# A change to a kernel

A Trainium2 kernel in raw Bass. Each change is traced through the code before it is run; then its result is given, and at the end why.

## The inputs

The reference program's inputs, by name, type and shape:

~~~text
x: float32 [32, 32, 128]
ctx_1024: float32 [32, 257, 128]
L0_xattn_wq: float32 [128, 128]
L0_xattn_bq: float32 [128]
L0_xattn_wk: float32 [128, 128]
L0_xattn_bk: float32 [128]
L0_xattn_wv: float32 [128, 128]
L0_xattn_bv: float32 [128]
L0_xattn_wo: float32 [128, 128]
L0_xattn_bo: float32 [128]
L0_attn_WA: float32 [128, 128]
L0_attn_WB: float32 [128, 128]
L0_attn_WAf: float32 [128, 128]
L0_attn_WBf: float32 [128, 128]
L0_attn_w1: float32 [1, 128]
L0_attn_w2: float32 [1, 128]
L0_attn_b: float32 [1]
L0_attn_Wc: float32 [1, 128]
L0_ffn_gate_kernel: float32 [128, 8]
L0_ffn_w0: float32 [8, 128, 512]
L0_ffn_w1: float32 [8, 128, 512]
L0_ffn_wo: float32 [8, 512, 128]
~~~

## The kernel

This version passes the check below. Parts that the changes do not touch are left out, as marked.

~~~python
from contextlib import ExitStack
import concourse.bass as bass
from concourse import mybir
F32 = mybir.dt.float32
F32R = mybir.dt.float32r
BF16 = mybir.dt.bfloat16
F16 = mybir.dt.float16
I32 = mybir.dt.int32
U32 = mybir.dt.uint32
ALU = mybir.AluOpType
ACT = mybir.ActivationFunctionType
AX = mybir.AxisListType
B, SQ, D = 32, 32, 128
SKV = 257
KEYS = 256
H, HD = 16, 8
G, J = 4, 4
TOK = B * SQ
NT = TOK // 128
BPT = 128 // SQ
E, F, FC = 8, 512, 4
HALF = TOK // 2
HT = NT // 2
TOPK = 2
SLOT_TILES = (TOPK * TOK + E * 127) // 128
SLOT_BUFS = 6
Y_BUFS = 4
LATE = 2
STORED = SLOT_TILES - LATE
TABLE_ROWS = TOPK * TOK
ROW = D + 2
EPS = 1e-5
Q_SCALE = float(HD) ** -0.5
# ... lines 34 to 40 stand in the diff
LATE_TILES = (4, 8)
def build(nc, x, ctx_keys, ctx_last, weights, mix_back, vectors, rows, gate, w01, wo, out):
    with ExitStack() as stack:
        def sb(name, shape, dt=F32):
            return stack.enter_context(nc.sbuf_tensor(name, shape, dt))
        def sem(name):
            return stack.enter_context(nc.semaphore(name))
        x_tok = sb("x_tok", [128, NT, D])
# ... lines 49 to 99 left out
        top_at = sb("top_at", [128, NT, 8], U32)
        top_d = sb("top_d", [128, NT])
        pick = sb("pick", [128, TOPK, NT, E])
        chosen = sb("chosen", [128, NT, E], BF16)
        before = sb("before", [128, 128], BF16)
# ... lines 105 to 107 left out
        tile_no = sb("tile_no", [128, SLOT_TILES])
        square = sb("square", [128, E, E])
        n_tiles = sb("n_tiles", [128, E])
        first_tile = sb("first_tile", [128, E])
        end_tile = sb("end_tile", [128, E])
        pick_rank = sb("pick_rank", [128, TOPK, NT, E])
        rank_of = sb("rank_of", [128, TOPK, NT])
        rank_at = sb("rank_at", [128, TOPK, NT], U32)
# ... lines 116 to 129 stand in the diff
        tile_after = sb("tile_after", [1, SLOT_TILES, E])
        tile_expert_f = sb("tile_expert_f", [1, SLOT_TILES])
        tile_expert = sb("tile_expert", [1, SLOT_TILES], I32)
        rows_tok = sb("rows_tok", [128, NT, TOPK, ROW])
        empty_row = sb("empty_row", [128, ROW])
        w01_sb = sb("w01_sb", [128, E, 2, F])
        wo_sb = sb("wo_sb", [128, E, FC, D])
        table_loader = sb("table_loader", [128, 1])
        slot_sb = [sb(f"slot_sb{n}", [128, ROW]) for n in range(SLOT_BUFS)]
        slot_meta = sb("slot_meta", [128, SLOT_TILES, 2])
        slot_ft = [sb(f"slot_ft{n}", [128, 128]) for n in range(2)]
        silu_sb = [sb(f"silu_sb{n}", [128, F]) for n in range(2)]
# ... lines 142 to 148 left out
        late_at = [z_ft[:, 0:TOK].rearrange("p (t r) -> p t r", r=128), sb("late_at1", [128, NT, 128])[:]]
# ... lines 150 to 153 left out
        bank = [stack.enter_context(nc.psum_tensor(f"bank{n}", [128, 512], F32)) for n in range(8)]
        s_bank = bank[0:4]
        pt_bank = bank[4:6]
        kv_bank = bank[6]
        o_bank = bank[7]
        x_in = [sem(f"x_in{n}") for n in range(2)]
        w_in, vec_in, row_in, gate_in, last_in = (
            sem(n) for n in ("w_in", "vec_in", "row_in", "gate_in", "last_in"))
        ctx_in = [sem(f"ctx_in{n}") for n in range(CTX_BUFS)]
        expert_in, table_stored = sem("expert_in"), sem("table_stored")
        slot_in = [sem(f"slot_in{n}") for n in range(SLOT_BUFS)]
        y_stored = [sem(f"y_stored{n}") for n in range(Y_BUFS)]
        plane_in = [sem(f"plane_in{n}") for n in range(2 * TOPK)]
        planes_added, sum_ready, out_done = sem("planes_added"), sem("sum_ready"), sem("out_done")
        kv_done, kv_ready, kv_bias_ready, k_last_ready, qbd_ready = (
            sem(n) for n in ("kv_done", "kv_ready", "kv_bias_ready", "k_last_ready", "qbd_ready"))
        scores_done, max_ready, probs_ready, pt_done, pt0_ready, pt1_ready = (
            sem(n) for n in ("scores_done", "max_ready", "probs_ready", "pt_done", "pt0_ready", "pt1_ready"))
        last_kept, pv_done, o_masked_ready, o_half_ready, o_added = (
            sem(n) for n in ("last_kept", "pv_done", "o_masked_ready", "o_half_ready", "o_added"))
        masks_ready, scales_ready, scale_rows_ready, spread_done, spread_read, att_ready = (
            sem(n) for n in ("masks_ready", "scales_ready", "scale_rows_ready", "spread_done", "spread_read", "att_ready"))
        slot_turned, slot_ft_ready, gate_half_done, up_half_done, silu_ready, hid_ready = (
            sem(n) for n in ("slot_turned", "slot_ft_ready", "gate_half_done", "up_half_done",
                             "silu_ready", "hid_ready"))
        meta_kept = sem("meta_kept")
        token_no_ready, zero_ready, planes_cleared, late_at_ready, late_spread = (
            sem(n) for n in ("token_no_ready", "zero_ready", "planes_cleared", "late_at_ready", "late_spread"))
        gate_w_ready, up_w_ready, y_done, y_ready = (
            sem(n) for n in ("gate_w_ready", "up_w_ready", "y_done", "y_ready"))
        pool_step, dve_step = sem("pool_step"), sem("dve_step")
        consts_ready, xbo_ready, blocks_ready = (
            sem(n) for n in ("consts_ready", "xbo_ready", "blocks_ready"))
        ctx_first_in = sem("ctx_first_in")
        head_var, head_shift, late_normed, head_turned, head_ft_ready, head_q_done, head_q_ready = (
            sem(n) for n in ("head_var", "head_shift", "late_normed", "head_turned", "head_ft_ready", "head_q_done", "head_q_ready"))
        head_normed = [sem(f"head_normed{n}") for n in range(2)]
        late_ft_ready, late_q_ready, first_q_ready = sem("late_ft_ready"), sem("late_q_ready"), sem("first_q_ready")
        var_ready = sem("var_ready")
        shift_ready, rstd_ready = sem("shift_ready"), sem("rstd_ready")
        normed, norm_turned, norm_ft_ready, z_ready, edges_ready = (
            [sem(f"{name}{g}") for g in range(len(GROUPS))]
            for name in ("normed", "norm_turned", "norm_ft_ready", "z_ready", "edges_ready"))
        kl_done, kl_ready, wo_done = sem("kl_done"), sem("kl_ready"), sem("wo_done")
        mix_in, mix_ready, vectors_done, mixed_done, gamma_ready, u_x1_ready = (
            sem(n) for n in ("mix_in", "mix_ready", "vectors_done", "mixed_done", "gamma_ready", "u_x1_ready"))
        last_rows_ready = sem("last_rows_ready")
        logits_done, top_ready, top_w_ready, chosen_ready, ranks_done = (
            sem(n) for n in ("logits_done", "top_ready", "top_w_ready", "chosen_ready", "ranks_done"))
        empty_ready, twin_ready, tile_expert_ready, x2_ready = (
# ... lines 204 to 211 stand in the diff
        def half(n):
            return slice(n * HALF, (n + 1) * HALF)
        def half_tiles(n):
            return slice(n * HT, (n + 1) * HT)
        def group(g):
            return range(*GROUPS[g])
        def group_tiles(g):
            return slice(*GROUPS[g])
# ... lines 220 to 225 left out
        wo_bank, mixed_bank = (bank[6], bank[3], bank[2]), (bank[5], bank[6], bank[7])
        turn1_bank, turn2_bank = (bank[0], bank[1], bank[4]), (bank[3], bank[0], bank[1])
        logits_bank = (bank[2], bank[3], bank[0])
        ranks = bank[7][:, 192:192 + NT * E]
# ... lines 230 to 240 left out
        def slot_loads(s):
            return 16 * (s // SLOT_BUFS + 1)
        @block.sync
        def _(sp):
# ... lines 245 to 265 left out
            for c in range(TOPK):
                sp.dma_start(planes[TOK * c:TOK * (c + 1), :].rearrange("(p t) d -> p t d", t=NT),
                             zero_rows[:].unsqueeze(1).to_broadcast([128, NT, D])).then_inc(planes_cleared, 16)
            for g in range(len(GROUPS)):
                for c in range(TOPK):
# ... lines 271 to 274 left out
                    sp.dma_start(table[TOK * c + tokens.start:TOK * c + tokens.stop, :].rearrange("(t p) r -> p t r", p=128),
                                 rows_tok[:, group_tiles(g), c, :]).then_inc(table_stored, 16)
# ... lines 277 to 289 left out
        def _(pool):
            steps = [0]
            def own(ins):
                steps[0] += 1
                ins.then_inc(pool_step, 1)
                pool.wait_ge(pool_step, steps[0])
            def inverse_roots(nth):
                for g in range(len(GROUPS)):
                    t = group_tiles(g)
                    pool.wait_ge(var_ready, len(GROUPS) * (nth - 1) + g + 1)
                    if g < len(GROUPS) - 1:
                        own(pool.tensor_tensor(rstd[:, t], var_eps[:, t], minus_half[:, t], ALU.pow))
                        pool.tensor_tensor(shift[:, t], minus_mean[:, t], rstd[:, t], ALU.mult).then_inc(shift_ready, 1)
                    else:
                        pool.tensor_tensor(rstd[:, t], var_eps[:, t], minus_half[:, t], ALU.pow).then_inc(rstd_ready, 1)
            def head_inverse_roots(n):
                pool.wait_ge(head_var, n + 1)
                t = slice(*HEAD_GROUPS[n])
                if n >= 2:
                    own(pool.tensor_tensor(rstd[:, t], var_eps[:, t], minus_half[:, t], ALU.pow))
                else:
                    own(pool.tensor_tensor(rstd[:, t], var_eps[:, t], minus_half[:, t], ALU.pow))
                    pool.tensor_tensor(shift[:, t], minus_mean[:, t], rstd[:, t], ALU.mult).then_inc(head_shift, 1)
            def late_normalise(i):
                pool.tensor_scalar(norm_tok[:, i, :], x_tok[:, i, :], mean_var[:, i, 0:1], rstd[:, i:i + 1],
                                   ALU.subtract, ALU.mult).then_inc(late_normed, 1)
            own(pool.memset(minus_half[:], -0.5))
            own(pool.memset(ident[:], 0.0))
            pool.affine_select(out=ident[:], in_=ident[:], compare_op=ALU.not_equal, fill=1.0, base=0,
                               pattern=[[-1, 128]], channel_multiplier=1).then_inc(consts_ready, 1)
            own(pool.memset(head_block[:], 1.0))
            own(pool.affine_select(out=head_block[:], in_=head_block[:], compare_op=ALU.is_ge, fill=0.0,
                                   base=0, pattern=[[-HD, H]], channel_multiplier=1))
            pool.affine_select(out=head_block[:], in_=head_block[:], compare_op=ALU.is_ge, fill=0.0,
                               base=HD - 1, pattern=[[HD, H]], channel_multiplier=-1).then_inc(blocks_ready, 1)
            head_inverse_roots(0)
            head_inverse_roots(1)
            def expert_constants():
                own(pool.memset(head_rows[:], 1.0))
                own(pool.affine_select(out=head_rows[:], in_=head_rows[:], compare_op=ALU.is_ge, fill=0.0,
                                       base=0, pattern=[[-SQ, J], [0, HD]], channel_multiplier=1))
                pool.affine_select(out=head_rows[:], in_=head_rows[:], compare_op=ALU.is_ge, fill=0.0,
                                   base=SQ - 1, pattern=[[SQ, J], [0, HD]], channel_multiplier=-1).then_inc(blocks_ready, 1)
                pool.iota(expert_no[:], [[1, E]], base=0, channel_multiplier=0,
                          allow_small_or_imprecise_dtypes=True).then_inc(consts_ready, 1)
                pool.memset(zero_rows[:], 0.0).then_inc(zero_ready, 1)
                own(pool.memset(empty_row[:], 0.0))
                pool.memset(empty_row[:, D + 1:ROW], float(TOPK * TOK)).then_inc(empty_ready, 1)
                pool.iota(rows_tok[:, :, :, D + 1], [[1, NT], [TOK, TOPK]], base=0, channel_multiplier=NT,
                          allow_small_or_imprecise_dtypes=True).then_inc(consts_ready, 1)
                pool.iota(token_no[:], [[1, NT], [NT, 128]], base=0, channel_multiplier=0,
                          allow_small_or_imprecise_dtypes=True).then_inc(token_no_ready, 1)
                pool.iota(tile_starts[:], [[128, E]], base=0, channel_multiplier=0,
                          allow_small_or_imprecise_dtypes=True).then_inc(consts_ready, 1)
                pool.iota(tile_no[:], [[1, SLOT_TILES]], base=0, channel_multiplier=0,
                          allow_small_or_imprecise_dtypes=True).then_inc(consts_ready, 1)
                pool.iota(row_back[:], [[-TOK, TOPK], [-128, NT]], base=TABLE_ROWS, channel_multiplier=-1,
# ... lines 347 to 354 stand in the diff
                own(pool.memset(before[:], 1.0))
                own(pool.memset(expert_before[:], 1.0))
                pool.affine_select(out=before[:], in_=before[:], compare_op=ALU.is_gt, fill=0.0, base=0,
                                   pattern=[[1, 128]], channel_multiplier=-1).then_inc(consts_ready, 1)
                pool.affine_select(out=expert_before[:], in_=expert_before[:], compare_op=ALU.is_gt, fill=0.0,
                                   base=0, pattern=[[1, E], [-1, E]], channel_multiplier=0).then_inc(consts_ready, 1)
            def mix_constants(m):
# ... lines 362 to 365 left out
                elif m == 1:
# ... lines 367 to 371 left out
            def residual(i):
                pool.wait_ge(row_in, 16)
                pool.wait_ge(x_in[min(i, 1)], 16)
                pool.tensor_tensor(x1_tok[:, i, :], x_tok[:, i, :], row_sb[:, 0, :], ALU.add).then_inc(xbo_ready, 1)
# ... lines 376 to 379 left out
            def queries(i):
# ... lines 381 to 387 left out
                pool.tensor_tensor(qbd_sb[i % 2][:],
                                   q_ft[:, tile(i)].rearrange("p (k q) -> p k q", q=SQ).unsqueeze(2).to_broadcast(shape),
                                   head_mask[:].unsqueeze(1).unsqueeze(3).to_broadcast(shape), ALU.mult
# ... lines 391 to 394 left out
            def add_heads(b):
                pool.wait_ge(o_masked_ready, b + 1)
                m, h = o_masked[b % 2], o_half[b % 2]
                pool.tensor_tensor(h[:], m[:, 0:2, :], m[:, 2:4, :], ALU.add).then_inc(o_half_ready, 1)
                pool.wait_ge(o_half_ready, b + 1)
                pool.tensor_tensor(o_ft[:, SQ * b:SQ * (b + 1)], h[:, 0, :], h[:, 1, :], ALU.add).then_inc(o_added, 1)
            def spread_scales(i):
# ... lines 402 to 406 left out
                pool.tensor_tensor(scale_rows[:, 0:parts, :, :, :].rearrange("p s k g q -> p (s k g) q"),
                                   scales[:, 0:parts, :].rearrange("p s n -> p (s n)").unsqueeze(2).to_broadcast(shape),
                                   query_ident[:].unsqueeze(1).to_broadcast(shape), ALU.mult).then_inc(scale_rows_ready, 1)
# ... lines 410 to 437 left out
            for g in range(len(GROUPS)):
                t = group_tiles(g)
                pool.wait_ge(normed[g], 1)
                pool.tensor_tensor(u_x1[:, t, :], norm_tok[:, t, :], x1_tok[:, t, :], ALU.add).then_inc(u_x1_ready, 1)
            inverse_roots(2)
            pool.wait_ge(normed[2], 2)
            for g in range(len(GROUPS)):
                t = group_tiles(g)
                pool.wait_ge(normed[g], 2)
                pool.tensor_copy(rows_tok[:, t, 1, 0:D], rows_tok[:, t, 0, 0:D]).then_inc(twin_ready, 1)
            def gather(s):
                pool.indirect_dma_start(slot_sb[s % SLOT_BUFS][:], None, table,
# ... lines 450 to 461 stand in the diff
            for s in range(STORED):
                pool.wait_ge(y_ready, s + 1)
                pool.indirect_dma_start(
                    planes, bass.IndirectOffsetOnAxis(y_row[s % Y_BUFS][:], 0), y_sb[s % Y_BUFS][:], None,
                    bounds_check=last_row, oob_is_err=False).then_inc(y_stored[s % Y_BUFS], 16)
                if s + SLOT_BUFS < SLOT_TILES:
                    pool.wait_ge(slot_turned, s + 1)
                    pool.wait_ge(meta_kept, s + 1)
                    gather(s + SLOT_BUFS)
            for n in range(2):
# ... lines 472 to 474 left out
                pool.tensor_tensor(planes_sb[1][:, t, :], planes_sb[0][:, t, :], planes_sb[1][:, t, :], ALU.add
                                   ).then_inc(planes_added, 1)
        @block.scalar
        def _(act):
            def normalise(nth, g, src, dst):
                act.wait_ge(shift_ready, 2 * (nth - 1) + g + 1)
                for t in group(g):
                    last = act.activation(dst[:, t, :], src[:, t, :], ACT.Identity, scale=rstd[:, t:t + 1],
                                          bias=shift[:, t:t + 1])
                last.then_inc(normed[g], 1)
            def shifted_features(g):
# ... lines 486 to 488 left out
                act.activation(z_batches(g)[:, :, 1:SQ], u[:, :, 1:SQ], ACT.Copy).then_inc(z_ready[g], 1)
                act.activation(end_ft[:, group_batches(g), SQ - 1:SQ], u[:, :, SQ - 1:SQ], ACT.Copy)
                act.activation(first_ft[:, group_batches(g), 0:1], u[:, :, 0:1], ACT.Copy).then_inc(edges_ready[g], 1)
            def gates(g):
                act.wait_ge(mixed_done, g + 1)
                columns = mixed_bank[g][:, 0:(D + 1) * len(group(g))].rearrange("p (t c) -> p t c", c=D + 1)[:, :, D]
                act.activation(gamma[:, group_tiles(g)], columns, ACT.Sigmoid, bias=vec_sb[:, V_B]).then_inc(gamma_ready, 1)
            def features(g):
                act.wait_ge(norm_turned[g], 2)
                act.activation(norm_ft[:, group_tokens(g)], turn2_bank[g][:, group_columns(g)], ACT.Copy
# ... lines 499 to 504 left out
            def head_normalise(n):
                act.wait_ge(head_shift, n + 1)
                for t in range(*HEAD_GROUPS[n]):
                    last = act.activation(norm_tok[:, t, :], x_tok[:, t, :], ACT.Identity, scale=rstd[:, t:t + 1],
                                          bias=shift[:, t:t + 1])
                last.then_inc(head_normed[n], 1)
            def head_features(n, src):
                act.wait_ge(head_turned, n + 1)
                t = slice(128 * HEAD_GROUPS[n][0], 128 * HEAD_GROUPS[n][1])
                act.activation(norm_ft[:, t], src, ACT.Copy).then_inc(head_ft_ready, 1)
# ... lines 515 to 519 left out
            act.activation(v_last[:], s_bank[0][:, B:2 * B], ACT.Copy).then_inc(kl_ready, 1)
            def softmax(b):
# ... lines 522 to 524 left out
                for g in range(G):
                    act.wait_ge(max_ready, G * b + g + 1)
                    act.activation(p_sb[b % 2][:, g, :], s_bank[g][:, 0:SKV], ACT.Exp, bias=neg_max[b % 2][:, g:g + 1],
                                   accum_out=sum_last[:, 0, b, g:g + 1]).then_inc(probs_ready, 1)
            def turned(b):
                for t in range(2):
# ... lines 531 to 533 left out
                    act.activation(pt_sb[b % 2][:, t, :], pt_bank[t][:], ACT.Copy).then_inc((pt0_ready, pt1_ready)[t], 1)
# ... lines 535 to 549 left out
            normalise(2, 0, x2_tok, rows_tok[:, :, 0, 0:D])
            gates(2)
            features(0)
            normalise(2, 1, x2_tok, rows_tok[:, :, 0, 0:D])
            features(1)
            for g in range(len(GROUPS)):
                act.wait_ge(top_ready, g + 1)
                for c in range(TOPK):
# ... lines 558 to 583 stand in the diff
        def _(pe):
            def keep_clock_up(products, free_bank):
                for _ in range(products):
                    pe.matmul(free_bank[:], ident[:], w_sb[:, 0:512], start=True, stop=True)
            def turn(nth, g, src, dst):
                pe.wait_ge(normed[g], nth)
                for n, t in enumerate(group(g)):
                    last = pe.transpose(dst[:, tile(n)], src[:, t, :], ident[:])
                last.then_inc(norm_turned[g], 1)
            def keep_warm(products):
                for _ in range(products):
                    pe.matmul(bank[3][:, 0:128], ident[:], ident[:], start=True, stop=True)
# ... lines 596 to 705 left out
            pe.wait_ge(consts_ready, 1)
# ... lines 707 to 738 left out
            keep_clock_up(1, bank[5])
# ... lines 740 to 748 left out
            rows = rows_tok[:, :, 0, 0:D]
            turn(2, 0, rows, turn2_bank[0])
            keep_clock_up(1, bank[4])
            logits(0)
            keep_clock_up(1, bank[4])
# ... lines 754 to 757 left out
            def keep_sum(n):
                pe.matmul(bank[(4, 6)[n]][:], ident[:], x2_tok[:, half_tiles(n), :].rearrange("p t d -> p (t d)"),
# ... lines 760 to 762 left out
            pe.wait_ge(consts_ready, 12)
            for t in range(NT):
                last = pe.matmul(bank[7][:, 128:128 + E], ones[:], chosen[:, t, :], start=(t == 0),
                                 stop=(t == NT - 1))
            last.then_inc(ranks_done, 1)
            pe.matmul(ranks, before[:], chosen[:].rearrange("p t e -> p (t e)"),
                      start=True, stop=False, skip_group_check=True)
            for t in range(1, NT):
                last = pe.matmul(ranks[:, t * E:NT * E], ones[:],
                                 chosen[:, 0:NT - t, :].rearrange("p t e -> p (t e)"),
                                 start=False, stop=(t == NT - 1), skip_group_check=True)
# ... lines 774 to 783 stand in the diff
                for n in range(TOPK * NT):
                    if n % NT == 0:
                        pe.wait_ge(at_slot_ready, n // NT + 1)
                    last = pe.matmul(bank[5][:, 0:SLOT_TILES], at_slot[:, n, :], row_in_tile[:, n, :],
                                     start=(n == 0), stop=(n == TOPK * NT - 1))
                last.then_inc(slot_row_done, 1)
            def turn_slots(s):
                pe.wait_ge(slot_in[s % SLOT_BUFS], slot_loads(s))
                if s >= 1:
                    pe.wait_ge(slot_ft_ready, s)
                pe.transpose(bank[7][:, 0:128], slot_sb[s % SLOT_BUFS][:, 0:D], ident[:]).then_inc(slot_turned, 1)
            def half_hidden(s, m):
                if m == 0:
                    pe.wait_ge(slot_ft_ready, s + 1)
                if s >= E:
                    pe.wait_ge((gate_w_ready, up_w_ready)[m], s - E + 1)
                if s >= 2:
                    pe.wait_ge((silu_ready, hid_ready)[m], s - 1)
                weights_now = w01_sb[:, s, m, :] if s < E else w01_now[s % 2][:, m, :]
                for c in range(FC):
                    last = pe.matmul(bank[2 * m + s % 2][:, tile(c)], weights_now[:, tile(c)], slot_ft[s % 2][:],
                                     start=True, stop=True)
                last.then_inc((gate_half_done, up_half_done)[m], 1)
            def project(s):
                pe.wait_ge(hid_ready, s + 1)
                if s >= 1:
                    pe.wait_ge(y_ready, s)
                for c in range(FC):
                    rows = wo_sb[:, s, c, :] if s < E else wo_sb[:, bass.ds(expert[s], 1), c, :].rearrange("p e d -> p (e d)")
                    last = pe.matmul(bank[5][:, 0:D], hid_ft[s % 2][:, c, :], rows,
                                     start=(c == 0), stop=(c == FC - 1))
                last.then_inc(y_done, 1)
            def spread_late(s):
                pe.wait_ge(late_at_ready, s - STORED + 1)
                pe.wait_ge(y_ready, s + 1)
                for n in range(2):
                    for t in range(HT):
                        last = pe.matmul(bank[(4, 6)[n]][:, tile(t)], late_at[s - STORED][:, HT * n + t, :],
                                         y_sb[s % Y_BUFS][:], start=False, stop=(s == SLOT_TILES - 1), skip_group_check=True)
                    last.then_inc(late_spread, 1)
            pe.wait_ge(expert_in, 32 * E)
            expert = {}
            def load_expert(s):
# ... lines 827 to 846 stand in the diff
            spread_late(SLOT_TILES - 1)
        @block.vector
        def _(dve):
            steps = [0]
            def own(ins):
                steps[0] += 1
                ins.then_inc(dve_step, 1)
                dve.wait_ge(dve_step, steps[0])
            def row_sums(g, src):
# ... lines 856 to 858 left out
                last.then_inc(dve_step, 1)
            def variances(g):
                dve.wait_ge(dve_step, steps[0])
                for t in group(g):
                    last = dve.bn_aggr(mean_var[:, t, :], stats[:, t, :])
                own(last)
                t = group_tiles(g)
                if g < len(GROUPS) - 1:
                    dve.tensor_scalar(minus_mean[:, t], mean_var[:, t, 0], -1.0, None, ALU.mult)
                dve.tensor_scalar(var_eps[:, t], mean_var[:, t, 1], EPS, None, ALU.add).then_inc(var_ready, 1)
            def normalise(nth, src, dst):
                dve.wait_ge(rstd_ready, nth)
                for t in group(2):
                    last = dve.tensor_scalar(dst[:, t, :], src[:, t, :], mean_var[:, t, 0:1],
                                             rstd[:, t:t + 1], ALU.subtract, ALU.mult)
# ... lines 874 to 884 left out
            def head_statistics(n):
# ... lines 886 to 896 left out
                dve.tensor_scalar(var_eps[:, t], mean_var[:, t, 1], EPS, None, ALU.add).then_inc(head_var, 1)
            def first_queries(batches):
# ... lines 899 to 902 left out
                for k in batches:
                    dve.scalar_tensor_tensor(
                        out=qbd_sb[0][:, k, :, :], in0=pt_bank[1][:, SQ * k:SQ * (k + 1)].unsqueeze(1).to_broadcast(shape),
                        scalar=vec_sb[:, V_BQ], in1=scaled_mask[:].unsqueeze(2).to_broadcast(shape),
                        op0=ALU.add, op1=ALU.mult).then_inc(first_q_ready, 1)
# ... lines 908 to 913 left out
            dve.tensor_scalar(kv_bias[:, 0, :], kv_bias[:, 0, :], vec_sb[:, V_BK], None, ALU.add).then_inc(kv_bias_ready, 1)
# ... lines 915 to 919 left out
            dve.wait_ge(consts_ready, 1)
# ... lines 921 to 923 left out
            dve.tensor_scalar(scaled_mask[:], head_mask[:], Q_SCALE, None, ALU.mult).then_inc(masks_ready, 1)
# ... lines 925 to 934 left out
            def keys_values(b):
# ... lines 936 to 938 left out
                dve.tensor_tensor(kv_sb[b % KV_BUFS][:, :, 0:KEYS], kv_bank[:].rearrange("p (s k) -> p s k", s=2), kv_bias[:],
                                  ALU.add).then_inc(kv_ready, 1)
            def take_output(b):
# ... lines 942 to 953 left out
                dve.tensor_tensor(o_masked[b % 2][:], o_bank[:, 0:128].rearrange("p (j q) -> p j q", q=SQ),
                                  head_mask[:].unsqueeze(2).to_broadcast(shape), ALU.mult).then_inc(o_masked_ready, 1)
# ... lines 956 to 970 left out
            def scale_keys(i):
                dve.wait_ge(o_added, BPT * (i + 1))
                dve.tensor_tensor(keys_part[:], o_bank[:, 128:256], o_ft[:, tile(i)], ALU.mult).then_inc(spread_read, 1)
            def finish_tile(i):
                dve.wait_ge(spread_read, i + 1)
                dve.scalar_tensor_tensor(out=att_ft[:, tile(i)], in0=last_part[:], scalar=vec_sb[:, V_BV],
                                         in1=keys_part[:], op0=ALU.add, op1=ALU.add).then_inc(att_ready, 1)
            def spread_last():
# ... lines 979 to 981 left out
                dve.tensor_tensor(scale_rows[:, 1, :, :, :].rearrange("p k g q -> p (k g) q"),
                                  scales[:, 1, :].unsqueeze(2).to_broadcast(shape),
                                  query_ident[:].unsqueeze(1).to_broadcast(shape), ALU.mult).then_inc(last_rows_ready, 1)
# ... lines 985 to 1000 left out
            for b in range(B + 2):
# ... lines 1002 to 1012 left out
                if b == B:
                    add_residual(0)
                    dve.wait_ge(vectors_done, 1)
                    dve.tensor_copy(mix_sb[:, :, D], bank[6][:, 384:386]).then_inc(mix_ready, 1)
# ... lines 1017 to 1038 left out
            def best(g):
# ... lines 1040 to 1042 left out
                own(last)
                dve.tensor_tensor(top_d[:, group_tiles(g)], top[:, group_tiles(g), 0], top[:, group_tiles(g), 1],
                                  ALU.subtract).then_inc(top_ready, 1)
            def best_at(g):
                for n, t in enumerate(group(g)):
                    last = dve.max_index(top_at[:, t, :], top[:, t, :], logits(g)[:, n, :])
# ... lines 1049 to 1054 left out
            normalise(2, x2_tok, rows_tok[:, :, 0, 0:D])
# ... lines 1056 to 1060 left out
            own(best_at(2))
            dve.wait_ge(consts_ready, 12)
            te = [128, NT, E]
            for c in range(TOPK):
                last = dve.tensor_tensor(pick[:, c, :, :], expert_no[:].unsqueeze(1).to_broadcast(te),
                                         top_at[:, :, c:c + 1].to_broadcast(te), ALU.is_equal)
            own(last)
            dve.tensor_tensor(chosen[:], pick[:, 0, :, :], pick[:, 1, :, :], ALU.add).then_inc(chosen_ready, 1)
            ee = [128, E, E]
            cte = [128, TOPK, NT, E]
            def later(ins):
                steps[0] += 1
                ins.then_inc(dve_step, 1)
# ... lines 1074 to 1084 stand in the diff
            ranked = later(dve.tensor_reduce(rank_of[:], pick_rank[:], AX.X, ALU.add))
            dve.wait_ge(dve_step, counted)
            squared = later(dve.tensor_tensor(square[:], n_tiles[:].unsqueeze(1).to_broadcast(ee), expert_before[:], ALU.mult))
            dve.wait_ge(dve_step, ranked)
            ranked = later(dve.tensor_copy(rank_at[:], rank_of[:]))
            dve.wait_ge(dve_step, squared)
            placed = later(dve.tensor_reduce(first_tile[:], square[:], AX.X, ALU.add))
# ... lines 1092 to 1123 stand in the diff
            se = [1, SLOT_TILES, E]
            own(dve.scalar_tensor_tensor(out=end_tile[:], in0=first_tile[:], scalar=float(E), in1=n_tiles[:],
                                         op0=ALU.add, op1=ALU.add))
            own(dve.tensor_tensor(tile_after[:], tile_no[0:1, 0:SLOT_TILES].unsqueeze(2).to_broadcast(se),
                                  end_tile[0:1, :].unsqueeze(1).to_broadcast(se), ALU.is_ge))
            own(dve.tensor_reduce(tile_expert_f[:], tile_after[:], AX.X, ALU.add))
            dve.tensor_scalar(tile_expert[:], tile_expert_f[:], float(E - 1), None, ALU.min
                              ).then_inc(tile_expert_ready, 1)
            def keep_meta(s):
                dve.wait_ge(slot_in[s % SLOT_BUFS], slot_loads(s))
                dve.tensor_copy(slot_meta[:, s, :], slot_sb[s % SLOT_BUFS][:, D:ROW]).then_inc(meta_kept, 1)
# ... lines 1135 to 1139 left out
            def place_late(s):
                n = s - STORED
                dve.wait_ge(meta_kept, s + 1)
                own(dve.tensor_scalar(late_token[n][:], slot_meta[:, s, 1:2], float(TOK), -float(TOK), ALU.is_ge, ALU.mult))
                own(dve.tensor_tensor(late_token[n][:], late_token[n][:], slot_meta[:, s, 1:2], ALU.add))
                dve.wait_ge(token_no_ready, 1)
                dve.wait_ge(slot_ft_ready, EARLY)
                dve.tensor_scalar(late_at[n], token_no[:], late_token[n][:], None, ALU.is_equal).then_inc(late_at_ready, 1)
            def weigh_output(s):
                dve.wait_ge(y_done, s + 1)
                dve.wait_ge(meta_kept, s + 1)
                if s >= Y_BUFS:
                    dve.wait_ge(y_stored[s % Y_BUFS], y_stores(s - Y_BUFS))
                if s < STORED:
                    dve.tensor_copy(y_row[s % Y_BUFS][:], slot_meta[:, s, 1:2])
                dve.tensor_scalar(y_sb[s % Y_BUFS][:], bank[5][:, 0:D], slot_meta[:, s, 0:1], None,
                                  ALU.mult).then_inc(y_ready, 1)
# ... lines 1157 to 1163 stand in the diff
                dve.wait_ge(silu_ready, s + 1)
                dve.wait_ge(up_half_done, s + 1)
                if s >= 2:
# ... lines 1167 to 1177 stand in the diff
            for n in range(2):
                dve.wait_ge(late_spread, 2 * (LATE - 1) + n + 1)
                dve.wait_ge(planes_added, n + 1)
                dve.tensor_tensor(out_sb[:, half_tiles(n), :].rearrange("p t d -> p (t d)"), bank[(4, 6)[n]][:],
                                  planes_sb[1][:, half_tiles(n), :].rearrange("p t d -> p (t d)"), ALU.add
                                  ).then_inc(sum_ready, 1)
def kernel(**inputs):
    import numpy as np
# ... lines 1186 to 1211 left out
~~~

## The check

Each version is built for the chip and then run in the instruction-level simulator with its race detector on. The run must end, and the outputs must be finite and agree with the reference within bounds. A version can fail by a data race, a semaphore race, a deadlock, NaN or inf, wrong values, a read of memory that it has not written, or a refusal by the build. The simulator fills memory that was never written with NaN and refuses most reads of bytes that still belong to an earlier tile.

## Change 1, to the kernel above

~~~diff
--- before.py
+++ after.py
@@ -34,7 +34,7 @@
 W_Q, W_K, W_V, W_O, W_B, W_BF = (slice(n * D, (n + 1) * D) for n in range(6))
 V_BQ, V_BK, V_BV, V_W1, V_W2, V_B = (slice(n, n + 1) for n in range(6))
 KV_BUFS, CTX_BUFS = 4, 3
-EARLY = 1
+EARLY = 2
 FAR = 4096
 GROUPS = ((0, 3), (3, 6), (6, 8))
 HEAD_GROUPS = ((0, 1), (1, 4), (4, 6), (6, 8))
@@ -116,14 +116,15 @@
         rank_tile = sb("rank_tile", [128, TOPK, NT], U32)
         first_of = sb("first_of", [128, TOPK, NT])
         slot_tile = sb("slot_tile", [128, TOPK, NT])
-        slot_in_tile = sb("slot_in_tile", [128, TOPK, NT])
+        slot_in_tile = sb("slot_in_tile", [128, TOPK, NT], F16)
         early_rank = sb("early_rank", [128, NT, EARLY])
         far_slot_nos = sb("far_slot_nos", [128, 128])
-        seven_less = sb("seven_less", [128, E])
-        overflow = sb("overflow", [128, TOPK, NT])
+        one_col = sb("one_col", [128, 1])
+        first_row = sb("first_row", [128, TOPK, NT])
+        beyond = sb("beyond", [128, TOPK, NT])
         row_back = sb("row_back", [128, TOPK, NT])
         slot_nos = sb("slot_nos", [128, 128], F16)
-        in_tile = sb("in_tile", [128, TOPK * NT, SLOT_TILES], F16)
+        in_tile = sb("in_tile", [128, TOPK * NT, SLOT_TILES - E], F16)
         row_in_tile = sb("row_in_tile", [128, TOPK * NT, SLOT_TILES], F16)
         at_slot = sb("at_slot", [128, TOPK * NT, 128], F16)
         slot_row = sb("slot_row", [128, SLOT_TILES], U32)
@@ -204,8 +205,8 @@
             sem(n) for n in ("empty_ready", "twin_ready", "tile_expert_ready", "x2_ready"))
         row_in_tile_ready, at_slot_ready, slot_row_done, slot_row_ready = (
             sem(n) for n in ("row_in_tile_ready", "at_slot_ready", "slot_row_done", "slot_row_ready"))
-        early_rank_ready = sem("early_rank_ready")
-        early_at_ready = [sem(f"early_at_ready{n}") for n in range(EARLY)]
+        early_rank_ready, apart_ready = (sem(n) for n in ("early_rank_ready", "apart_ready"))
+        pool_at_ready, act_at_ready = ([sem(f"{name}{n}") for n in range(EARLY)] for name in ("pool_at_ready", "act_at_ready"))
         block = stack.enter_context(nc.Block())
         def tile(t):
             return slice(t * 128, (t + 1) * 128)
@@ -347,8 +348,7 @@
                           allow_small_or_imprecise_dtypes=True).then_inc(consts_ready, 1)
                 pool.iota(far_slot_nos[:], [[1, 128]], base=-FAR, channel_multiplier=0,
                           allow_small_or_imprecise_dtypes=True).then_inc(consts_ready, 1)
-                pool.iota(seven_less[:], [[-1, E]], base=E - 1, channel_multiplier=0,
-                          allow_small_or_imprecise_dtypes=True).then_inc(consts_ready, 1)
+                pool.memset(one_col[:], 1.0).then_inc(consts_ready, 1)
                 pool.iota(slot_nos[:], [[1, 128]], base=0, channel_multiplier=0,
                           allow_small_or_imprecise_dtypes=True).then_inc(consts_ready, 1)
                 pool.memset(ones[:], 1.0).then_inc(consts_ready, 1)
@@ -450,12 +450,13 @@
                                         bass.IndirectOffsetOnAxis(slot_row[:, s:s + 1], 0)
                                         ).then_inc(slot_in[s % SLOT_BUFS], 16)
             pool.wait_ge(early_rank_ready, 1)
-            for t in range(NT):
-                pool.tensor_scalar(late_at[0][:, t, :], far_slot_nos[:], early_rank[:, t, 0:1], None, ALU.is_equal
-                                   ).then_inc(early_at_ready[0], 1)
+            for s in range(EARLY):
+                for t in range(HT):
+                    pool.tensor_scalar(late_at[s][:, t, :], far_slot_nos[:], early_rank[:, t, s:s + 1], None, ALU.is_equal
+                                       ).then_inc(pool_at_ready[s], 1)
             pool.wait_ge(table_stored, 16 * (TOPK * len(GROUPS) + 1))
             pool.wait_ge(slot_row_ready, 1)
-            for s in range(SLOT_BUFS):
+            for s in (2, 0, 3, 1, 4, 5):
                 gather(s)
             last_row = pool.to_reg(TOPK * TOK - 1)
             pool.wait_ge(planes_cleared, 16 * TOPK)
@@ -558,26 +559,50 @@
                     act.activation(rows_tok[:, group_tiles(g), c, D], top_d[:, group_tiles(g)], ACT.Sigmoid,
                                    scale=1.0 - 2.0 * c).then_inc(top_w_ready, 1)
             act.activation(table_loader[:], minus_half[:, 0:1], ACT.Silu)
+            def early_apart(s, t):
+                act.activation(late_at[s][:, t, :], far_slot_nos[:], ACT.Abs, scale=-1.0,
+                               bias=early_rank[:, t, s:s + 1]).then_inc(apart_ready, 1)
+            def early_at(s, t):
+                act.wait_ge(apart_ready, HT * s + t - HT + 1)
+                act.activation(late_at[s][:, t, :], late_at[s][:, t, :], ACT.Relu, scale=-1.0,
+                               bias=one_col[:]).then_inc(act_at_ready[s], 1)
+            def early_one_hots(s):
+                early_apart(s, HT)
+                for t in range(HT, NT):
+                    if t + 1 < NT:
+                        early_apart(s, t + 1)
+                    early_at(s, t)
+            def gate_silu(s):
+                act.wait_ge(gate_half_done, s + 1)
+                if s >= 2:
+                    act.wait_ge(hid_ready, s - 1)
+                act.activation(silu_sb[s % 2][:], bank[s % 2][:], ACT.Silu).then_inc(silu_ready, 1)
             def slot_features(s):
                 act.wait_ge(slot_turned, s + 1)
                 if s >= 2:
                     act.wait_ge(up_half_done, s - 1)
-                act.activation(slot_ft[s % 2][:], bank[7][:, 0:128], ACT.Copy).then_inc(slot_ft_ready, 1)
+                source = (bank[3], bank[1])[s] if s < EARLY else bank[7]
+                act.activation(slot_ft[s % 2][:], source[:, 0:128], ACT.Copy).then_inc(slot_ft_ready, 1)
             def gate_weights(s):
                 expert = act.value_load(tile_expert[0:1, s:s + 1], min_val=0, max_val=E - 1)
                 act.wait_ge(gate_half_done, s - 1)
                 act.activation(w01_now[s % 2][:, 0, :], w01_sb[:, bass.ds(expert, 1), 0, :].rearrange("p e f -> p (e f)"),
                                ACT.Copy).then_inc(gate_w_ready, 1)
+            act.wait_ge(consts_ready, 12)
+            act.wait_ge(early_rank_ready, 1)
+            early_one_hots(0)
             slot_features(0)
+            early_one_hots(1)
+            gate_silu(0)
+            slot_features(1)
             act.wait_ge(expert_in, 32 * E)
             act.wait_ge(tile_expert_ready, 1)
-            for s in range(SLOT_TILES):
-                if s + 1 < SLOT_TILES:
+            for s in range(1, SLOT_TILES):
+                if EARLY < s < SLOT_TILES - 1:
                     slot_features(s + 1)
-                act.wait_ge(gate_half_done, s + 1)
-                if s >= 2:
-                    act.wait_ge(hid_ready, s - 1)
-                act.activation(silu_sb[s % 2][:], bank[s % 2][:], ACT.Silu).then_inc(silu_ready, 1)
+                gate_silu(s)
+                if s <= EARLY:
+                    slot_features(s + 1)
                 if E <= s + 1 < SLOT_TILES:
                     gate_weights(s + 1)
         @block.tensor
@@ -774,10 +799,11 @@
             last.then_inc(ranks_done, 1)
             keep_sum(1)
             def early_features(s):
-                for t in range(NT):
-                    pe.wait_ge(early_at_ready[s], t + 1)
-                    last = pe.matmul(bank[7][:, 0:128], rows_tok[:, t, 0, 0:D], late_at[s][:, t, :],
-                                     start=(t == 0), stop=(t == NT - 1))
+                for n in range(NT):
+                    ready, t = ((pool_at_ready, act_at_ready)[n % 2], n // 2 + HT * (n % 2))
+                    pe.wait_ge(ready[s], n // 2 + 1)
+                    last = pe.matmul((bank[3], bank[1])[s][:, 0:128], rows_tok[:, t, 0, 0:D], late_at[s][:, t, :],
+                                     start=(n == 0), stop=(n == NT - 1))
                 last.then_inc(slot_turned, 1)
             def name_slots():
                 pe.wait_ge(row_in_tile_ready, 1)
@@ -827,20 +853,23 @@
                 expert[s] = pe.value_load(tile_expert[0:1, s:s + 1], min_val=0, max_val=E - 1)
             early_features(0)
             half_hidden(0, 0)
+            half_hidden(0, 1)
+            early_features(1)
             name_slots()
-            half_hidden(0, 1)
-            turn_slots(1)
-            pe.wait_ge(slot_row_ready, 1)
             for s in range(1, SLOT_TILES):
                 half_hidden(s, 0)
                 if s + 1 == E:
                     pe.wait_ge(tile_expert_ready, 1)
                 if E <= s + 1 < SLOT_TILES:
                     load_expert(s + 1)
-                if s + 1 < SLOT_TILES:
+                if EARLY < s < SLOT_TILES - 1:
                     turn_slots(s + 1)
                 half_hidden(s, 1)
+                if s == 1:
+                    pe.wait_ge(slot_row_ready, 1)
                 project(s - 1)
+                if s <= EARLY:
+                    turn_slots(s + 1)
                 if s > STORED:
                     spread_late(s - 1)
             project(SLOT_TILES - 1)
@@ -1074,11 +1103,11 @@
                 return steps[0]
             dve.wait_ge(ranks_done, 2)
             rank = ranks.rearrange("p (t e) -> p t e", e=E)
+            dve.scalar_tensor_tensor(out=early_rank[:], in0=chosen[:, :, 0:EARLY], scalar=-float(FAR), in1=rank[:, :, 0:EARLY],
+                                     op0=ALU.mult, op1=ALU.add).then_inc(early_rank_ready, 1)
             squared = later(dve.tensor_tensor(square[:, :, 1:E], bank[7][:, 128:128 + E].unsqueeze(2).to_broadcast([128, E, E - 1]),
                                               tile_starts[:, 1:E].unsqueeze(1).to_broadcast([128, E, E - 1]), ALU.is_gt))
             picked = later(dve.tensor_tensor(pick_rank[:], pick[:], rank.unsqueeze(1).to_broadcast(cte), ALU.mult))
-            dve.scalar_tensor_tensor(out=early_rank[:], in0=chosen[:, :, 0:EARLY], scalar=-float(FAR), in1=rank[:, :, 0:EARLY],
-                                     op0=ALU.mult, op1=ALU.add).then_inc(early_rank_ready, 1)
             dve.wait_ge(dve_step, squared)
             counted = later(dve.tensor_reduce(n_tiles[:], square[:, :, 1:E], AX.X, ALU.add))
             dve.wait_ge(dve_step, picked)
@@ -1092,32 +1121,36 @@
             dve.wait_ge(dve_step, ranked)
             ranked = later(dve.tensor_scalar(rank_tile[:], rank_at[:], 7, None, ALU.logical_shift_right))
             dve.wait_ge(dve_step, placed)
-            placed = later(dve.tensor_tensor(end_tile[:], first_tile[:], seven_less[:], ALU.add))
+            picked = later(dve.tensor_tensor(pick_rank[:], pick[:],
+                                             first_tile[:].unsqueeze(1).unsqueeze(1).to_broadcast(cte), ALU.mult))
             dve.wait_ge(dve_step, ranked)
+            ranked = later(dve.tensor_scalar(beyond[:], rank_tile[:], 0, -64.0, ALU.is_equal, ALU.mult))
+            kept = later(dve.scalar_tensor_tensor(out=first_row[:], in0=rank_tile[:], scalar=0.0, in1=row_back[:],
+                                                  op0=ALU.is_equal, op1=ALU.mult))
+            dve.wait_ge(dve_step, picked)
+            placed = later(dve.tensor_reduce(first_of[:], pick_rank[:], AX.X, ALU.add))
+            dve.wait_ge(dve_step, ranked)
+            ranked = later(dve.scalar_tensor_tensor(out=beyond[:], in0=beyond[:], scalar=float(E - 1), in1=rank_tile[:],
+                                                    op0=ALU.add, op1=ALU.add))
             slotted = later(dve.scalar_tensor_tensor(out=slot_in_tile[:], in0=rank_tile[:], scalar=-128.0, in1=rank_of[:],
                                                      op0=ALU.mult, op1=ALU.add))
+            dve.wait_ge(dve_step, ranked)
+            placed = later(dve.tensor_tensor(slot_tile[:], first_of[:], beyond[:], ALU.add))
+            dve.wait_ge(dve_step, kept)
+            by_choice = row_in_tile[:].rearrange("p (c t) s -> p c t s", c=TOPK)
+            dve.tensor_tensor(by_choice[:, :, :, 0:E], pick[:], first_row[:].unsqueeze(3).to_broadcast(cte), ALU.mult)
             dve.wait_ge(dve_step, placed)
-            picked = later(dve.tensor_tensor(pick_rank[:], pick[:],
-                                             end_tile[:].unsqueeze(1).unsqueeze(1).to_broadcast(cte), ALU.mult))
-            ranked = later(dve.tensor_scalar(overflow[:], rank_tile[:], 0, None, ALU.is_gt))
-            dve.wait_ge(dve_step, picked)
-            own(dve.tensor_reduce(first_of[:], pick_rank[:], AX.X, ALU.add))
-            own(dve.tensor_tensor(first_of[:], first_of[:], rank_tile[:], ALU.add))
-            own(dve.tensor_tensor(first_of[:], first_of[:], overflow[:], ALU.mult))
-            own(dve.tensor_tensor(slot_tile[:], first_of[:], top_at[:, :, 0:TOPK].rearrange("p t c -> p c t"), ALU.add))
-            ne = [128, TOPK, NT, SLOT_TILES]
+            ne = [128, TOPK, NT, SLOT_TILES - E]
             own(dve.tensor_tensor(in_tile[:].rearrange("p (c t) s -> p c t s", c=TOPK),
                                   slot_tile[:].unsqueeze(3).to_broadcast(ne),
-                                  tile_no[:].unsqueeze(1).unsqueeze(1).to_broadcast(ne), ALU.is_equal))
-            dve.tensor_tensor(row_in_tile[:].rearrange("p (c t) s -> p c t s", c=TOPK),
-                              in_tile[:].rearrange("p (c t) s -> p c t s", c=TOPK),
+                                  tile_no[:, E:SLOT_TILES].unsqueeze(1).unsqueeze(1).to_broadcast(ne), ALU.is_equal))
+            dve.tensor_tensor(by_choice[:, :, :, E:SLOT_TILES], in_tile[:].rearrange("p (c t) s -> p c t s", c=TOPK),
                               row_back[:].unsqueeze(3).to_broadcast(ne), ALU.mult).then_inc(row_in_tile_ready, 1)
             dve.wait_ge(dve_step, slotted)
+            at_all = [128, NT, 128]
             for c in range(TOPK):
-                for t in range(NT):
-                    last = dve.tensor_scalar(at_slot[:, NT * c + t, :], slot_nos[:], slot_in_tile[:, c, t:t + 1], None,
-                                             ALU.is_equal)
-                last.then_inc(at_slot_ready, 1)
+                dve.tensor_tensor(at_slot[:, NT * c:NT * (c + 1), :], slot_nos[:].unsqueeze(1).to_broadcast(at_all),
+                                  slot_in_tile[:, c, :].unsqueeze(2).to_broadcast(at_all), ALU.is_equal).then_inc(at_slot_ready, 1)
             dve.wait_ge(slot_row_done, 1)
             dve.tensor_scalar(slot_row[:], bank[5][:, 0:SLOT_TILES], -1.0, float(TABLE_ROWS), ALU.mult, ALU.add
                               ).then_inc(slot_row_ready, 1)
@@ -1157,7 +1190,10 @@
             dve.wait_ge(expert_in, 32 * E)
             dve.wait_ge(tile_expert_ready, 1)
             for s in range(SLOT_TILES):
-                if EARLY <= s < SLOT_TILES - 1:
+                if s == EARLY:
+                    keep_meta(0)
+                    weigh_output(0)
+                elif EARLY < s < SLOT_TILES - 1:
                     keep_meta(s + 1)
                 if E <= s + 1 < SLOT_TILES:
                     up_weights(s + 1)
@@ -1167,11 +1203,13 @@
                     dve.wait_ge(y_done, s - 1)
                 dve.tensor_tensor(hid_ft[s % 2][:].rearrange("p c r -> p (c r)"), silu_sb[s % 2][:], bank[2 + s % 2][:],
                                   ALU.mult).then_inc(hid_ready, 1)
-                if s == 0:
-                    keep_meta(0)
+                if s == EARLY:
                     keep_meta(1)
-                if s >= 1:
+                if s >= EARLY:
                     weigh_output(s - 1)
+                if s == EARLY:
+                    keep_meta(2)
+                    keep_meta(3)
                 if STORED <= s + 1 < SLOT_TILES:
                     place_late(s + 1)
             weigh_output(SLOT_TILES - 1)
~~~

### Trace

1. Hunks in order.
- EARLY 1→2.
- Buffers: slot_in_tile becomes F16, seven_less→one_col, overflow→first_row and beyond, in_tile 23→15 columns.
- Semaphores: early_at_ready → pool_at_ready[2], act_at_ready[2], apart_ready.
- Pool: one_col memset. The one-hots of tiles 0..3 for both s. Gather order 2,0,3,1,4,5.
- ACT: Abs/Relu one-hots of tiles 4..7, gate_silu, sources bank 3/1, reordered loop.
- PE: early_features into bank 3/1, both early slots before name_slots, slot_row_ready wait moved, turn_slots moved for s=1,2.
- DVE: early_rank first, new slot arithmetic, at_slot in two ops, later keep_meta/weigh_output.

2. Constants. SLOT_TILES = 3064//128 = 23, STORED = 21, HT = 4. Does consts_ready still reach 12? ident, expert_no, rows_tok, tile_starts, tile_no, row_back, far_slot_nos, one_col, slot_nos, ones, before, expert_before: twelve, taking row_back and ones as one each. one_col replaces seven_less one for one. ACT's wait of 12 covers one_col.

3. Space. Bytes per partition: in_tile 736→480, seven_less 32→one_col 4, overflow 64→two of 64, early_rank 32→64, slot_in_tile 64→32. The net is a decrease. Semaphores grow by four, to roughly 130 of the 256 on the core, of which some are reserved.

4. One-hot values. early_rank = rank − 4096·chosen. For a chosen token the match is rank−4096 == j−4096. ACT computes |early_rank − far|, an integer that is 0 on a match, then Relu(1−x): 1 on a match, else 0. An unchosen token gives at least 4096−127. Exact in fp32. Abs and Relu are cheap filler in every table set by the Trainium skill's ScalarE page, so the Silu set serves. Both pointer biases are [128,1].

5. apart_ready by hand. s=0: apart(4)→1, apart(5)→2, at(4) waits 4·0+4−4+1=1; at(7) waits 4. s=1: at(4) waits 5, the first increment of that round; at(7) waits 8. Each in-place Relu therefore waits for its Abs.

6. PE early_features. n=0: pool, t=0, wait 1. n=1: act, t=4, wait 1. n=7: act, t=7, wait 4. Pool increments in order t=0..3, ACT in order 4..7, so counts and tiles agree. start at n=0, stop at n=7; all eight tiles are covered once.

7. Are late_at bytes free? late_at[0] is z_ft, and ACT now writes its upper half. ACT waits early_rank_ready, set by DVE after ranks_done 2 from PE, behind the z_ft matmuls. Later place_late waits `slot_ft_ready, EARLY` = 2. That follows slot_turned 2, hence the early matmuls reading both buffers and all Pool and ACT writes. Closed for late_at[1] as well.

8. Banks. Bank 3 was logits_bank[1] and bank 1 turn2_bank[2]. DVE's best_at runs before chosen, and the early matmuls follow chosen through early_rank. For bank 1, ACT's features(2) precedes logits(2); that wait is in left-out lines, but max over those logits feeds chosen. half_hidden(1,0) overwrites bank 1 and half_hidden(1,1) bank 3. The first waits slot_ft_ready 2, so both ACT reads are over.

9. Bank 7. Moving early_rank ahead of square and pick_rank releases PE while DVE still reads ranks. Does PE then write bank 7? Early writes are in 3 and 1, half_hidden(0) in 0 and 2, name_slots in 5. The first bank 7 write is turn_slots(2), after `pe.wait_ge(slot_row_ready, 1)`, which DVE raises after those reads. No collision.

10. Bank 5. name_slots writes it, DVE reads it into slot_row, project(0) rewrites it. The moved slot_row_ready wait stands just before project(0), and nothing between touches bank 5.

11. Slot arithmetic. Old slot for an overflow row: first_tile+(7−e)+rank_tile+e. New: first_of + 7 + rank_tile, identical. For rank_tile 0: first_of−57, at most 15−57, which matches no tile_no 8..22. Columns 0..7 come from pick × (rank_tile==0) × row_back, the old meaning. row_back is at most 2048, exact in F16; slot_in_tile is 0..127, exact. end_tile is now first written by the tail op before its read.

12. DVE ordering. picked(first_tile) waits placed, and pick_rank's former reader was waited. beyond's second write waits ranked of the first. first_of precedes that op in step count, so the slot_tile wait on the larger count covers it. first_row is guarded by kept; slot_tile by placed; in_tile by own. at_slot waits slotted. The first row_in_tile write carries no increment, but the later VectorE op on the strict FIFO does, with an own() wait on a step issued after it. Closed.

13. Operand shapes. by_choice slices are [128,2,8,8] and [128,2,8,15], matching cte and ne. at_slot is [128,8,128] with slot_in_tile broadcast innermost. early_rank's one PSUM input is rank. `tensor_scalar(beyond, rank_tile, 0, -64.0, …)` mixes int and float immediates on a U32 input; the skill gives immediates as fp32, and 0 is the same either way.

14. Deadlock, first trips. PE: early(0) → ACT slot_ft_ready 1 → half_hidden(0,0),(0,1) → early(1) needs act_at_ready[1]; ACT issues that before gate_silu(0), no wait on PE beyond slot_turned 1. name_slots needs only DVE. half_hidden(1,·), project(0) needs hid_ready 1: DVE s=0 has silu 1 and up 1. turn_slots(2) needs slot_in[2]=16 and slot_ft_ready 2. ACT s=1: silu(1), then slot_features(2) on slot_turned 3, up_half_done 1.

15. s=2. DVE keep_meta(0), weigh_output(0) on y_done 1 → y_ready 1. PE half_hidden(2,·) on slot_ft_ready 3, then project(1) on y_ready 1 and hid_ready 2, then turn_slots(3). DVE hid(2) on silu 3, y_done 1, then keep_meta(1), weigh_output(1), keep_meta(2),(3). ACT silu(2), slot_features(3) on slot_turned 4, up_half_done 2. No cycle.

16. Middle and last. s=3: turn_slots(4), slot_features(4) and keep_meta(4) agree. s=5: keep_meta(6) needs gather(6), which needs y_ready 1, slot_turned 1, meta_kept 1. s=21 turns slot 22 and keeps meta 22; s=22 has none. meta_kept increments 0,1,2,3,4..22 in order; weigh_output covers 0..22 once. place_late(21) at s=20 follows keep_meta(21).

17. Gather order. Each slot has its own semaphore, and slots 0 and 1 are read only by keep_meta. gather(6) and gather(7) wait meta_kept 1 and 2, so no reload precedes the read. The order 2,0,3,1 changes no count.

18. No fault was found. The riskiest access is DVE's read of ranks in bank 7 after early_rank is released; the slot_row_ready wait ahead of turn_slots(2) closes it. Remaining doubt lies in left-out lines and the mixed immediates. The forecast is a pass.

Verdict before the run: it passes the check (chance of passing: 87 in 100).

### Result

The version passed the check. It also gave the right result on a Trainium2 chip.

## Why change 1 passed

A near version failed with a data race:

~~~text
PsumBankConflict: PSUM bank conflict (core 0): PE WRITE(bank7) and the earlier DVE READ(bank7) both use PSUM bank 7, partitions 0-31, and nothing orders them: the earlier instruction is DVE instruction #360 and engine PE is only synchronized with DVE instructions through #358.
Prior Instruction I-4902 : DVE TensorTensor out=[dt.float32@pick_rank_set:[[128, 128], [1, 128]]] in=[dt.float32@pick_set:[[128, 128], [1, 128]], dt.float32@bank7_set+192:[[512, 128], [0, 2], [1, 64]]] op=AluOpType.mult  update:S[dve_step]++1
[cut]
~~~

From that version to this one:

~~~diff
--- before.py
+++ after.py
@@ -582,5 +582,5 @@
                 if s >= 2:
                     act.wait_ge(up_half_done, s - 1)
-                source = bank[1] if s == 1 else bank[7]
+                source = (bank[3], bank[1])[s] if s < EARLY else bank[7]
                 act.activation(slot_ft[s % 2][:], source[:, 0:128], ACT.Copy).then_inc(slot_ft_ready, 1)
             def gate_weights(s):
@@ -803,5 +803,5 @@
                     ready, t = ((pool_at_ready, act_at_ready)[n % 2], n // 2 + HT * (n % 2))
                     pe.wait_ge(ready[s], n // 2 + 1)
-                    last = pe.matmul((bank[7], bank[1])[s][:, 0:128], rows_tok[:, t, 0, 0:D], late_at[s][:, t, :],
+                    last = pe.matmul((bank[3], bank[1])[s][:, 0:128], rows_tok[:, t, 0, 0:D], late_at[s][:, t, :],
                                      start=(n == 0), stop=(n == NT - 1))
                 last.then_inc(slot_turned, 1)
~~~

The fragile point is `early_rank` moving ahead of the other two bank 7 readers. Once it completes, `early_rank_ready` lets Pool and ACT build the one-hots that start PE's early matmuls, while `square` and `pick_rank` may still be reading bank 7. Before the change, `early_rank` was issued after both, so on VectorE's strict FIFO its increment followed their reads, and early matmuls into bank 7 were safe.

Here `(bank[3], bank[1])[s][:, 0:128]` keeps these matmuls out of bank 7, and ACT reads the same banks. PE's first later write to bank 7 is `turn_slots(2)`. Before it, PE waits for `row_in_tile_ready` in `name_slots` and again at `pe.wait_ge(slot_row_ready, 1)`; DVE raises both after `dve.wait_ge(dve_step, picked)`.

The near version used `bank[7]` for slot 0. Its message names the `pick_rank` read, DVE #360, with PE synchronized only through #358. Program order (`early_rank`, `square`, `pick_rank`) makes #358 likely `early_rank`. The deciding rule is in the Trainium skill's PSUM page: guard by bank and quadrant, not address. Columns 0 to 127 and 192 to 255 are disjoint, yet share the bank.

The trace in hindsight. The forecast was right. Step 9 decided it: it asked whether PE could write bank 7 while DVE still reads `ranks`, and answered with banks 3, 1, 0, 2 and 5 before `turn_slots(2)`. Step 8 closed the reuse of banks 3 and 1. One detail of step 8 is false: it names ACT's `features(2)` as the earlier reader of bank 1, but from `normalise(2, 0, ...)` on the printed ACT stream calls only `features(0)` and `features(1)`, and group 2 is normalised on DVE, so that read must stand in left-out lines of another engine. Steps 7 and 8 rested partly on left-out lines, for the last users of `z_ft` and the logits banks. The pass settles, for this build and simulator run, those doubts and the mixed immediates of step 13; the separate chip run also gave the right result.

To carry over. When a signalling instruction is moved ahead of its neighbours on one queue, list the reads its increment used to cover, and check that nothing released by it writes their PSUM bank, even at other columns.
